# A change to a kernel

A Trainium2 kernel in raw Bass. Each change is traced through the code before it is run; then its result is given, and at the end why.

## The inputs

The reference program's inputs, by name, type and shape:

~~~text
x: float32 [6250, 160]
src: int32 [100000]
dst: int32 [100000]
edge_attr_10: float32 [100000, 10]
edge_attr_12: float32 [100000, 12]
edge_attr_3: float32 [100000, 3]
edge_attr_4: float32 [100000, 4]
edge_attr_64: float32 [100000, 64]
edge_attr_8: float32 [100000, 8]
node_vec1: float32 [6250, 1]
node_vec1_n2: float32 [6250, 1]
node_vec1_n3: float32 [6250, 1]
L0_gnn_W_sc0: float32 [64, 64]
L0_gnn_W_sc1: float32 [32, 32]
L0_gnn_W_l1_0: float32 [64, 64]
L0_gnn_W_l1_1: float32 [32, 32]
L0_gnn_W_fc1: float32 [12, 100]
L0_gnn_W_fc2: float32 [100, 192]
L0_gnn_W_l2_0: float32 [96, 64]
L0_gnn_W_l2_1: float32 [96, 32]
L1_gnn_Ws_sc_a: float32 [64, 64]
L1_gnn_Wv_sc_a: float32 [32, 32]
L1_gnn_Ws_sc_c: float32 [64, 64]
L1_gnn_Wv_sc_c: float32 [32, 32]
L1_gnn_Ws_l1_a: float32 [64, 64]
L1_gnn_Wv_l1_a: float32 [32, 32]
L1_gnn_Ws_l1_c: float32 [64, 64]
L1_gnn_Wv_l1_c: float32 [32, 32]
L1_gnn_W_fc1: float32 [10, 100]
L1_gnn_W_fc2: float32 [100, 192]
L1_gnn_Ws_l2_a: float32 [96, 96]
L1_gnn_Wv_l2_a: float32 [96, 96]
L1_gnn_Ws_l2_c: float32 [96, 96]
L1_gnn_Wv_l2_c: float32 [96, 96]
L1_gnn_Ws_l3: float32 [96, 64]
L1_gnn_Wv_l3: float32 [96, 32]
L2_gnn_W_skip0: float32 [64, 96]
L2_gnn_W_skip1: float32 [32, 32]
L2_gnn_W_nl0: float32 [64, 64]
L2_gnn_W_nl1: float32 [32, 32]
L2_gnn_W_fc1: float32 [64, 64]
L2_gnn_W_fc2: float32 [64, 224]
L2_gnn_W_out_s: float32 [96, 96]
L2_gnn_W_out_v: float32 [128, 32]
L3_gnn_sc_w0: float32 [64, 64]
L3_gnn_sc_w1: float32 [32, 32]
L3_gnn_lin1_w0: float32 [64, 64]
L3_gnn_lin1_w1: float32 [32, 32]
L3_gnn_fc_w1: float32 [8, 64]
L3_gnn_fc_w2: float32 [64, 192]
L3_gnn_lin2_w0: float32 [96, 64]
L3_gnn_lin2_w1: float32 [96, 32]
L3_gnn_lin3_w: float32 [96, 1]
~~~

## The kernel

This version passes the check below. Parts that the changes do not touch are left out, as marked.

~~~python
from contextlib import ExitStack
import numpy as np
import concourse.bass as bass
from concourse import mybir
F32 = mybir.dt.float32
I32 = mybir.dt.int32
BF16 = mybir.dt.bfloat16
U16 = mybir.dt.uint16
ALU = mybir.AluOpType
ACT = mybir.ActivationFunctionType
N = 6250
E = 100000
D = 160
BN = 123
NB = 51
NPAD = BN * NB
LAST = N - (NB - 1) * BN
EC = 782
EPAD = 128 * EC
NOKEY = NPAD - 1
G = 4
GE = 128 * G
NG = 252
ROWS = EPAD + GE
RA, RB = 36, 72
CHA, CHB = 34, 16
NCHA = EC // CHA
SB0, SB1 = 102, 144
SBU = (2, 0, 2, 0)
NT0 = 49
SLOOP = NT0 * sum(SBU)
assert SB0 + 2 * SLOOP + 2 * SB1 == EC and EC % CHA == 0
BLK, LAG = 4, 10
ND2, KT2 = 13, 3
NBK = -(-NB // BLK)
def chunks(c0, n):
    return [(c, min(CHB, c0 + n - c)) for c in range(c0, c0 + n, CHB)]
BCH = [chunks(0, SB0), chunks(SB0 + SLOOP, SB1), chunks(SB0 + 2 * SLOOP + SB1, SB1)]
BL0 = [SB0, SB0 + SLOOP + SB1]
MAGIC = 12582912.0
C_S, C_X = float(np.sin(np.pi / 8)), float(np.cos(np.pi / 8))
R3 = float(np.sqrt(3.0))
LAYERS = [
    dict(t="A", kf=12, c0=0, hid=100, wn=192, vb=96, ch=128, nch=3, scale=float(1 / np.sqrt(12.0)), fn=ACT.Silu),
    dict(t="A", kf=10, c0=12, hid=100, wn=192, vb=96, ch=128, nch=3, scale=1.0, fn=ACT.Silu),
    dict(t="B", kf=64, c0=0, hid=64, wn=224, vb=128, ch=120, nch=4, scale=1.0, fn=ACT.Relu),
    dict(t="A", kf=8, c0=22, hid=64, wn=192, vb=96, ch=128, nch=3, scale=float(1 / np.sqrt(8.0)), fn=ACT.Silu),
]
YC, SRCC, LOCC = 30, 34, 35
SHC, DSTC, LOCB, POSC = 64, 69, 70, 71
_INS = [
# ... lines 52 to 60 left out
def program(nc, A, out):
    ctx = ExitStack()
    with ctx:
        def sb(name, shape, dt=F32):
            return ctx.enter_context(nc.sbuf_tensor(name, shape, dt))
        def sem(name):
            return ctx.enter_context(nc.semaphore(name))
        TA = nc.dram_tensor("TA", (ROWS, RA), F32).ap()
        TB = nc.dram_tensor("TB", (ROWS, RB), F32).ap()
        PB = nc.dram_tensor("PB", (EPAD, RB - 64), F32).ap()
        HT = nc.dram_tensor("HT", (NPAD, D), F32).ap()
        SC = nc.dram_tensor("SC", (NPAD, 192), F32).ap()
        X = sb("X", [BN, NB, D])
        ACC = sb("ACC", [128, NB * 4 * BN])
        WK = sb("WK", [128, 11736])
        NP = WK[:, 8704:11736]
        PS = ctx.enter_context(nc.psum_tensor("PS", [128, 4096], F32))
        ident = sb("ident", [128, 128])
# ... lines 79 to 81 left out
        SA, SCC = sb("SA", [BN, NB]), sb("SCC", [BN, NB])
        STT = sb("STT", [BN, NB, 6])
        MV = sb("MV", [BN, NB, 2])
        VE, RS, NM = sb("VE", [BN, NB]), sb("RS", [BN, NB]), sb("NM", [BN, NB])
        ANG, KK, SN, CS = sb("ANG", [BN, NB]), sb("KK", [BN, NB]), sb("SN", [BN, NB]), sb("CS", [BN, NB])
        TI = [sb("TIA", [64, 256], I32), sb("TIB", [64, 256], I32)]
        BKO = [sb("BKOA", [128, 256]), sb("BKOB", [128, 256])]
        NIF = sb("NIF", [1, 1])
        NI = [sb("NIA", [1, 1], I32), sb("NIB", [1, 1], I32)]
        FLG = sb("FLG", [1, 1], I32)
        WS = [sb("WS0", [64, 128]), sb("WS1", [128, 128]), sb("WS2", [64, 160]), sb("WS3", [64, 128])]
        KV = [sb("KV0", [96, 192]), sb("KV1", [96, 2, 192]), sb("KV2", [96, 192]), sb("KV3", [96, 192])]
        F1 = [sb(f"F1_{l}", [p["kf"], p["hid"]]) for l, p in enumerate(LAYERS)]
        F2 = [sb(f"F2_{l}", [p["hid"], p["wn"]]) for l, p in enumerate(LAYERS)]
        OS = [ACC[0:96, 24000 + o:24000 + o + n] for o, n in ((0, 64), (64, 128), (192, 96), (288, 64))]
        OV = [ACC[0:p, 24352 + o:24352 + o + n] for o, n, p in ((0, 32, 96), (32, 64, 96), (96, 32, 128), (128, 32, 96))]
        OS[1], OV[1] = (t.rearrange("p (a n) -> p a n", a=2) for t in (OS[1], OV[1]))
        WO = [sb(f"WO{l}", [p["ch"], p["nch"], (160, 320, 192, 160)[l]]) for l, p in enumerate(LAYERS)]
        L3W = sb("L3W", [96, 1])
        ZERO = sb("ZERO", [128, 1])
        RSC = sb("RSC", [128, 2])
        def wk(a, n, p=128):
            return WK[0:p, a:a + n]
        keyA, keyB = wk(0, EC).bitcast(I32), wk(EC, EC).bitcast(I32)
        nxt = wk(2 * EC, EC).bitcast(I32)
# ... lines 107 to 110 left out
        PX = ACC[:, 0:EC * (RB - 64)].rearrange("p (c f) -> p c f", f=RB - 64)
# ... lines 112 to 117 left out
        LT, ONE = NP[:, 0:128], NP[:, 128:256]
        CNT, INC, OFF = (NP[:, 256 + i * NB:256 + (i + 1) * NB] for i in range(3))
        CF = NP[:, 410:411]
        GI, CMP, BASF = NP[:, 640:896], NP[0:NB, 896:1152], NP[:, 1152:1408]
        GRP, DD, DDB, NGF = NP[0:NB, 411:412], NP[0:NB, 412:413], NP[0:NB, 1408:1536], NP[0:1, 413:414]
        ICC = NP[0:NB, 414:415]
        at = 0
        def take(n, p=128):
            nonlocal at
            v = WK[0:p, at:at + n]
            at += n
            return v
        TT = [take(G * RB) for _ in range(4)]
        GB = [take(G * D).rearrange("p (t f) -> p t f", t=G) for _ in range(2)]
        ET = [take(GE) for _ in range(2)]
        HH = [take(GE) for _ in range(2)]
        OH = [take(G * BN).rearrange("p (t f) -> p t f", t=G) for _ in range(2)]
        MS = [take(G * 480) for _ in range(2)]
        tq = [take(G * 32).rearrange("p (t f) -> p t f", t=G) for _ in range(2)]
        tu = [take(G * 32).rearrange("p (t f) -> p t f", t=G) for _ in range(2)]
        ty = [take(G * 64).rearrange("p (t f) -> p t f", t=G) for _ in range(1)] * 2
        tt_ = [take(G * 64).rearrange("p (t f) -> p t f", t=G) for _ in range(1)] * 2
        tp = [take(G * 96).rearrange("p (t c f) -> p t c f", t=G, c=3) for _ in range(1)] * 2
        tw = take(G * 160).rearrange("p (t c f) -> p t c f", t=G, c=5)
        tx = take(G * 96).rearrange("p (t c f) -> p t c f", t=G, c=3)
        assert at <= 11736, at
        SL = [tw.rearrange("p t c f -> p (t c f)")[:, i * 2 * RB:(i + 1) * 2 * RB] for i in range(4)]
        stageM = [WK[:, 5464 + i * CHB * RB:5464 + (i + 1) * CHB * RB] for i in range(2)]
        h = [NP[0:BN, i * 160:(i + 1) * 160] for i in range(4)]
        hT = [NP[:, 640 + i * 384:1024 + i * 384].rearrange("p (a n) -> p a n", a=3) for i in range(2)]
        EV = [NP[0:BN, 1408 + i * 352:1760 + i * 352] for i in range(2)]
        SK = [NP[0:BN, 2112 + i * 192:2304 + i * 192] for i in range(2)]
        OUTB = WK[0:BN, 0:NB * D].rearrange("p (j d) -> p j d", j=NB)
        SB = 10
        SK3 = [WK[0:BN, NB * D + i * SB * D:NB * D + (i + 1) * SB * D].rearrange("p (j d) -> p j d", j=SB) for i in range(2)]
        OO = [WK[0:BN, 2432 + i * 192:2624 + i * 192] for i in range(2)]
        SG = [WK[0:BN, 2816 + i * 96:2912 + i * 96] for i in range(2)]
        FP = [WK[0:BN, 3008 + i * 160:3168 + i * 160] for i in range(2)]
        hz = [WK[0:BN, 3328 + i * 320:3648 + i * 320] for i in range(2)]
        RW = [NP[0:96, 1856 + i * 96:1952 + i * 96] for i in range(4)]
        RWT = [NP[0:96, 2368 + i * 96:2464 + i * 96] for i in range(4)]
        RW3s, RW3v = NP[0:96, 2880:2944], NP[0:96, 2944:2976]
        def bank(i, n=512, p=128):
            return PS[0:p, i * 512:i * 512 + n]
        psW = [PS[:, i * 1024:(i + 1) * 1024].rearrange("p (t f) -> p t f", t=G) for i in range(2)]
        psH, psT = bank(4), bank(5)
        psA = [bank(6), bank(7)]
        psN = [bank(0), bank(1)]
        psO = [bank(i) for i in (2, 3, 0, 1)]
        psC = [bank(4), bank(5)]
        nT, nR = [bank(4), bank(5)], [bank(6), bank(7)]
        s_key, s_x, s_ld, s_w, s_ws, s_sh = (sem(n) for n in ("s_key", "s_x", "s_ld", "s_w", "s_ws", "s_sh"))
        s_g, s_gm = sem("s_g"), sem("s_gm")
        s_d, s_a, s_p = sem("s_d"), sem("s_a"), sem("s_p")
        s_zf = sem("s_zf")
        s_cn, s_cp, s_pos, s_bk = sem("s_cn"), sem("s_cp"), sem("s_pos"), sem("s_bk")
        s_sq, s_sqd, s_shd = sem("s_sq"), sem("s_sqd"), sem("s_shd")
        s_fl, s_gc, s_gi, s_gd, s_gq, s_rk = (sem(n) for n in ("s_fl", "s_gc", "s_gi", "s_gd", "s_gq", "s_rk"))
        s_nx, s_tb, s_free, s_tab = sem("s_nx"), sem("s_tb"), sem("s_free"), sem("s_tab")
# ... lines 177 to 182 left out
        s_hd = [[sem(f"s_hd{l}{i}") for i in range(2)] for l in range(4)]
        s_oo, s_xo, s_wz, s_wo, s_pa, s_ox, s_tl = (sem(n) for n in ("s_oo", "s_xo", "s_wz", "s_wo", "s_pa", "s_ox", "s_tl"))
        s_sk = [[sem(f"s_sk{l}{i}") for i in range(2)] for l in (2, 3)]
        s_o, s_sg, s_hz = sem("s_o"), sem("s_sg"), sem("s_hz")
        s_an, s_sn = sem("s_an"), sem("s_sn")
        s_az, s_le, s_out = sem("s_az"), sem("s_le"), sem("s_out")
        s_go, s_pe, s_sp = sem("s_go"), sem("s_pe"), sem("s_sp")
        s_rt, s_rc, s_rp = sem("s_rt"), sem("s_rc"), sem("s_rp")
        class Edge:
            def __init__(self, l):
                self.L = [sem(f"e{l}_L{i}") for i in range(4)]
                self.G = [sem(f"e{l}_G{i}") for i in range(2)]
                self.T, self.E, self.F1, self.S, self.F2, self.M, self.A, self.V, self.D, self.N = (
                    sem(f"e{l}_{n}") for n in ("T", "E", "F1", "S", "F2", "M", "A", "V", "D", "N"))
        EG = [Edge(l) for l in range(4)]
        block = ctx.enter_context(nc.Block())
        NKEYS = 2
        loads = []
        def kron(l, a, col, W):
            t = KV[l][:, a, :] if l == 1 else KV[l][:, :]
            for c in range(3):
                loads.append((t[32 * c:32 * c + 32, col + 32 * c:col + 32 * c + 32], W))
        w = A
        loads += [(WS[0][:, 0:64], w["L0_gnn_W_l1_0"]), (WS[0][:, 64:128], w["L0_gnn_W_sc0"])]
# ... lines 207 to 227 left out
        places = []
        for l, p in enumerate(LAYERS):
            ns = 96 if l == 2 else 64
            for a in range(2 if l == 1 else 1):
                o_s = OS[l][:, a, :] if l == 1 else OS[l]
                o_v = OV[l][:, a, :] if l == 1 else OV[l]
                blocks = [(0, 96, a * 160, ns, o_s)]
                blocks += [(96 + c * p["vb"], p["vb"], a * 160 + ns + 32 * c, 32, o_v) for c in range(3)]
                for f0, m, col, nn, src in blocks:
                    for k in range(p["nch"]):
                        x0, x1 = max(f0, k * p["ch"]), min(f0 + m, (k + 1) * p["ch"])
                        if x0 < x1:
                            places.append((WO[l][x0 - k * p["ch"]:x1 - k * p["ch"], k, col:col + nn],
                                           src[x0 - f0:x1 - f0, :]))
        def ended(lo, t):
            j = t - 1 if lo == 2 else t
            return j // BLK if 0 <= j < NB and (j % BLK == BLK - 1 or j == NB - 1) else None
        def htile(l, j):
            return slice(j * BN, (j + 1) * BN)
        @block.sync
        def _(eng):
            eng.dma_start(keyA, A["keya"].rearrange("(p c) -> p c", p=128)).then_inc(s_key, 16)
            eng.dma_start(nxt, A["keyn"].rearrange("(p c) -> p c", p=128)).then_inc(s_nx, 16)
            eng.dma_start(keyB, A["keyb"].rearrange("(p c) -> p c", p=128)).then_inc(s_key, 16)
# ... lines 252 to 265 left out
            for c in range(0, EC, CHA):
                if k >= 2:
                    eng.wait_ge(s_free, k - 1)
                eng.dma_start(stage[k % 2][:, 0:CHA * RA], v[:, c * RA:(c + CHA) * RA]).then_inc(s_stg[k % 2], 16)
                k += 1
            eng.wait_ge(s_tb, 1)
            eng.dma_start(PB.rearrange("(p c) f -> p (c f)", p=128), ACC[:, 0:EC * (RB - 64)]).then_inc(s_px, 16)
            eng.wait_ge(s_px, 16)
            ev = A["eb"].rearrange("(p c) f -> p c f", p=128)
            pv = PB.rearrange("(p c) f -> p c f", p=128)
            def rows_b(t, c, m, sm):
                st = t[:, 0:m * RB].rearrange("p (c f) -> p c f", f=RB)
                eng.dma_start(st[:, :, 0:64], ev[:, c:c + m, :] if isinstance(c, int) else ev[:, bass.ds(c, m), :])\
                   .then_inc(sm, 16)
                eng.dma_start(st[:, :, 64:RB], pv[:, c:c + m, :] if isinstance(c, int) else pv[:, bass.ds(c, m), :])\
                   .then_inc(sm, 16)
# ... lines 282 to 289 left out
            def put(j):
                eng.wait_ge(s_xo, NB * 3 + j + 1)
                r = BN if j < NB - 1 else LAST
                eng.dma_start(out[j * BN:j * BN + r, :], X[0:r, j, :]).then_inc(s_out, 16)
            for l, p in enumerate(LAYERS):
                e, b = EG[l], 0 if p["t"] == "A" else 1
                R, T = (RA, TA) if b == 0 else (RB, TB)
# ... lines 297 to 300 left out
                if l:
                    eng.wait_ge(s_le, l)
                eng.wait_ge(s_bk, NKEYS)
                n = eng.value_load(NI[b][0:1, 0:1], min_val=NT0 + 1, max_val=NG // 4 - 1)
                def load(i, u):
                    eng.wait_ge(e.M, i * 4 + (u + 1))
                    if l == 2:
                        eng.wait_ge(e.N, i * 4 + (u + 1))
                    r = eng.value_load(TI[b][32:33, bass.ds(i * 4 + (u + 1), 1)], min_val=0, max_val=EPAD)
                    eng.dma_start(TT[u][:, 0:G * R], T[bass.ds(r, GE), :].rearrange("(p t) f -> p (t f)", t=G))\
                       .then_inc(e.L[u], 16)
                if l < 2:
                    def slot(i, u):
                        if not isinstance(i, int) or l:
                            eng.wait_ge(s_bs[u], i * (16 * SBU[u]) + 16 * SBU[u] * NT0 * l)
                            eng.sem_inc(s_sp, 1)
                        rows_b(SL[u], i * sum(SBU) + (BL0[l] + sum(SBU[:u])), SBU[u], s_bl[u])
                    for u in range(4):
                        load(0, u)
                    eng.wait_ge(s_xn, NB * (l + 1))
                    for i in range(2):
                        eng.wait_ge(s_hd[l][i], 16 * (NB - NB // 2 if i == 0 else NB // 2))
                    for u in (0, 2):
                        slot(0, u)
# ... lines 325 to 360 left out
        def _(eng):
# ... lines 362 to 369 left out
            eng.wait_ge(s_g, 8)
            eng.memset(ident[:, :], 0.0).then_inc(s_g, 1)
            eng.memset(LT, 1.0).then_inc(s_g, 1)
            eng.wait_ge(s_g, 10)
# ... lines 374 to 382 left out
            eng.iota(iota1[:, :], [[1, BN]], base=1, channel_multiplier=0,
                     allow_small_or_imprecise_dtypes=True).then_inc(s_g, 1)
            eng.iota(GI[:, :], [[1, 256]], base=-1, channel_multiplier=0,
                     allow_small_or_imprecise_dtypes=True).then_inc(s_gm, 1)
            k = 0
            def fill(st, sl):
                eng.tensor_copy(st[:, :, SRCC:SRCC + 1].bitcast(I32), keyB[:, sl].unsqueeze(2)).then_inc(s_prep, 1)
                eng.tensor_scalar(st[:, :, LOCC:LOCC + 1], keyA[:, sl].unsqueeze(2), 1.0, None, ALU.add).then_inc(s_prep, 1)
            def place(T, ps, st, sm):
                for q in range(st.shape[1]):
                    eng.indirect_dma_start(out=T[:, :], out_offset=bass.IndirectOffsetOnAxis(ap=ps(q), axis=0),
                                           in_=st[:, q, :], in_offset=None).then_inc(sm, 16)
# ... lines 395 to 438 left out
            for l, p in enumerate(LAYERS):
# ... lines 440 to 453 left out
                m = 32 if l >= 2 else 16
                eng.wait_ge(s_hd[l][0], m * (NB - NB // 2))
                eng.wait_ge(s_hd[l][1], m * (NB // 2))
                def gather(i, u):
                    idx = TT[u][:, 0:G * R].rearrange("p (t f) -> p t f", t=G)
                    eng.wait_ge(e.L[u], i * 16 + 16)
                    eng.wait_ge(e.M, i * 4 + (u + 3))
                    eng.sem_inc(s_go, 1)
                    for t in range(G):
                        eng.indirect_dma_start(
                            out=GB[u % 2][:, t, :], out_offset=None, in_=HT[:, :],
                            in_offset=bass.IndirectOffsetOnAxis(ap=idx[:, t, vc:vc + 1].bitcast(I32), axis=0))\
                           .then_inc(e.G[u % 2], 16)
                def scatter(i, u):
                    r = SBU[u]
                    st = SL[u][:, 0:r * RB].rearrange("p (c f) -> p c f", f=RB)
                    eng.wait_ge(s_bl[u], i * 32 + (32 * NT0 * l + 32))
                    eng.sem_inc(s_go, 1)
                    place(TB, lambda q: st[:, q, POSC:POSC + 1].bitcast(I32), st, s_bs[u])
# ... lines 473 to 482 left out
        def _(eng):
# ... lines 484 to 486 left out
            for b in range(NKEYS):
# ... lines 488 to 490 left out
                if b == 0:
                    eng.matmul(psO[1][:, 72:73], ONE, CF, start=True, stop=True)
                eng.matmul(psO[1][0:NB, 64:65], CNT, ONE[:, 0:1], start=True, stop=True).then_inc(s_cp, 1)
                eng.wait_ge(s_gc, b + 1)
                eng.matmul(psC[1][0:NB, 0:1], LT[0:NB, 0:NB], GRP, start=True, stop=True)
                eng.matmul(psC[1][:, 1:2], ONE[0:NB, :], GRP, start=True, stop=True).then_inc(s_gi, 1)
                eng.wait_ge(s_gd, b + 1)
                eng.matmul(psC[0][:, 0:256], ONE[0:NB, :], CMP, start=True, stop=True)
                eng.matmul(psC[0][:, 256:512], DDB, CMP, start=True, stop=True).then_inc(s_gq, 1)
            eng.wait_ge(s_w, 16 * len(loads))
            for i in range(4):
# ... lines 502 to 508 left out
            def phase(lo, ln):
# ... lines 510 to 564 left out
                if lo is not None:
                    eng.wait_ge(s_wo, 16 * len(places))
                if lo == 3:
                    for j in range(NB):
# ... lines 569 to 583 left out
            for l, p in enumerate(LAYERS):
# ... lines 585 to 588 left out
                R = RA if b == 0 else RB
# ... lines 590 to 593 left out
                def edge_t(i, u, d):
                    u2, c = (u + d) % 4, (u + d) // 4
                    ef = TT[u2][:, 0:G * R].rearrange("p (t f) -> p t f", t=G)
                    eng.wait_ge(e.L[u2], i * 16 + (16 * c + 16))
                    if not (isinstance(i, int) and i * 4 + u + d == 0):
                        eng.wait_ge(e.E, i * 4 + (u + d))
                    eng.sem_inc(s_pe, 1)
                    for t in range(G):
                        m = eng.transpose(psT[0:kf_, t * 128:(t + 1) * 128], ef[:, t, p["c0"]:p["c0"] + kf_], ident[:, :])
                    m.then_inc(e.T, 1)
                def edge_f1(i, u, d):
                    q = (u + d) % 2
                    eng.wait_ge(e.E, i * 4 + (u + d + 1))
                    if not (isinstance(i, int) and i * 4 + u + d == 0):
                        eng.wait_ge(e.S, i * 4 + (u + d))
                    eng.sem_inc(s_pe, 1)
                    eng.matmul(psH[0:hid, :], F1[l][:, :], ET[q][0:kf_, :], start=True, stop=True).then_inc(e.F1, 1)
                def edge_f2(i, u, d):
                    q = (u + d) % 2
                    eng.wait_ge(e.S, i * 4 + (u + d + 1))
                    eng.wait_ge(e.M, i * 4 + (u + d + 3))
                    for t in range(G):
                        m = eng.matmul(psW[q][:, t, 0:wn], HH[q][0:hid, t * 128:(t + 1) * 128], F2[l][:, :],
                                       start=True, stop=True)
                    m.then_inc(e.F2, 1)
                def edge_a(i, u):
                    q = u % 2
                    ms = MS[q][:, 0:G * nm].rearrange("p (t f) -> p t f", t=G)
                    eng.wait_ge(e.M, i * 4 + (u + 5))
                    if l == 2:
                        eng.wait_ge(e.N, i * 4 + (u + 5))
                    eng.wait_ge(e.V, i * 4 + (u + 1))
                    for k in range(nch):
                        for t in range(G):
                            m = eng.matmul(psA[q][0:ch, k * BN:(k + 1) * BN], ms[:, t, k * ch:(k + 1) * ch], OH[q][:, t, :],
                                           start=(t == 0), stop=(t == G - 1))
                    m.then_inc(e.A, 1)
# ... lines 631 to 636 left out
                eng.wait_ge(s_az, l + 1)
                eng.matmul(psA[1][0:ch, 0:nch * BN], ACC[0:1, 0:ch], ACC[0:1, 0:nch * BN], start=True, stop=True).then_inc(e.A, 1)
                with eng.Fori(0, n) as i:
                    for u in range(4):
                        edge_f2(i, u, 1)
                        edge_f1(i, u, 2)
                        edge_a(i, u)
                        edge_t(i, u, 3)
                eng.wait_ge(e.T, n * 4 + 3)
                eng.wait_ge(e.F1, n * 4 + 2)
                eng.wait_ge(e.F2, n * 4 + 1)
                eng.wait_ge(e.E, n * 4 + (2 if l == 2 else 3))
                eng.wait_ge(e.S, n * 4 + 2)
                eng.wait_ge(s_le, l + 1)
                phase(l, l + 1 if l < 3 else None)
        @block.scalar
        def _(eng):
            own = 0
            eng.wait_ge(s_sq, 1)
            eng.activation(bq, bq, ACT.Sqrt, scale=1.0 / 3.0).then_inc(s_sqd, 1)
            def phase(lo, ln):
                def root(k):
                    eng.wait_ge(s_ve, ln * NBK + k + 1)
                    sl = slice(k * BLK, min(NB, (k + 1) * BLK))
                    eng.activation(VE[:, sl], VE[:, sl], ACT.Sqrt).then_inc(s_sd, 1)
# ... lines 662 to 674 left out
                def evac(j):
                    base = ln * NB
                    eng.wait_ge(s_po, base + j + 1)
                    if j >= 2:
                        eng.wait_ge(s_hd[ln][j % 2], (32 if ln >= 2 else 16) * (j // 2))
                    if base + j >= 2:
                        eng.wait_ge(s_xn, base + j - 1)
                    w = 352 if ln == 2 else 320
                    eng.activation(EV[j % 2][:, 0:w], nR[j % 2][0:BN, 0:w], ACT.Copy,
                                   scale=Z1[:, j:j + 1] if ln in (0, 3) else 1.0).then_inc(s_ev, 1)
                def store(j):
                    eng.wait_ge(s_ev, ln * NB + j + 1)
                    eng.dma_start(HT[htile(ln, j), :], EV[j % 2][:, 0:160]).then_inc(s_hd[ln][j % 2], 16)
                    if ln >= 2:
                        k = 192 if ln == 2 else 160
                        eng.dma_start(SC[htile(ln, j), 0:k], EV[j % 2][:, 160:160 + k]).then_inc(s_hd[ln][j % 2], 16)
                def gate(j):
                    eng.wait_ge(s_o, j + 1)
                    if j >= 2:
                        eng.wait_ge(s_xo, 2 * NB + j - 1)
                    eng.activation(SG[j % 2], OO[j % 2][:, 0:96], ACT.Sigmoid).then_inc(s_sg, 1)
                def clear(j):
                    if j == 0:
                        eng.wait_ge(s_wz, 5)
                        if lo == 1:
                            a = NB * LAYERS[1]["nch"] * BN
                            eng.activation(ACC[:, a:], ZERO[:, :].to_broadcast([128, NB * BN]), ACT.Copy)
                    eng.wait_ge(s_oo, lo * NB + j + 1)
                    m = LAYERS[lo]["nch"] * BN
                    x = eng.activation(ACC[:, j * m:(j + 1) * m], ZERO[:, :].to_broadcast([128, m]), ACT.Copy)
                    if j == NB - 1:
                        x.then_inc(s_az, 1)
                def spare(j):
                    eng.wait_ge(s_oo, lo * NB + j + 1)
                    eng.activation(OUTB[:, j, :], psO[j % 4][0:BN, 0:160], ACT.Copy).then_inc(s_ox, 1)
                if lo == 3:
                    eng.wait_ge(s_tl, 1)
# ... lines 712 to 736 left out
            for l, p in enumerate(LAYERS):
                kf_, hid, vb = p["kf"], p["hid"], p["vb"]
                base = l * NB
                e, b = EG[l], 0 if p["t"] == "A" else 1
                eng.wait_ge(s_bk, NKEYS)
                n = eng.value_load(NI[b][0:1, 0:1], min_val=NT0 + 1, max_val=NG // 4 - 1)
                def edge_e(i, u, d):
                    eng.wait_ge(e.T, i * 4 + (u + d + 1))
                    if not (isinstance(i, int) and i * 4 + u + d < 2):
                        eng.wait_ge(e.F1, i * 4 + (u + d - 1))
                    eng.activation(ET[(u + d) % 2][0:kf_, :], psT[0:kf_, :], ACT.Copy).then_inc(e.E, 1)
                def edge_s(i, u, d):
                    eng.wait_ge(e.F1, i * 4 + (u + d + 1))
                    if not (isinstance(i, int) and i * 4 + u + d < 2):
                        eng.wait_ge(e.F2, i * 4 + (u + d - 1))
                    eng.activation(HH[(u + d) % 2][0:hid, :], psH[0:hid, :], p["fn"], scale=p["scale"]).then_inc(e.S, 1)
                if l == 2:
                    eng.sem_inc(e.N, 4)
                edge_e(0, 0, 0)
                edge_e(0, 0, 1)
                if l != 2:
                    edge_e(0, 0, 2)
                edge_s(0, 0, 0)
                edge_s(0, 0, 1)
                def edge_n(i, u):
                    q = u % 2
                    tb = TT[u][:, 0:G * RB].rearrange("p (t f) -> p t f", t=G)
                    m4 = MS[q][:, 0:G * 480].rearrange("p (t f) -> p t f", t=G)
                    eng.wait_ge(e.D, i * (4 * ND2) + (u * ND2 + KT2))
                    for t in range(G):
                        for c in range(3):
                            m = eng.activation(m4[:, t, 96 + 128 * c:160 + 128 * c], tt_[q][:, t, :], ACT.Copy,
                                               scale=tb[:, t, SHC + c:SHC + c + 1])
                    m.then_inc(e.N, 1)
                with eng.Fori(0, n) as i:
                    for u in range(4):
                        if l == 2:
                            edge_n(i, u)
                            edge_e(i, u, 2)
                            edge_s(i, u, 2)
                        else:
                            edge_s(i, u, 2)
                            edge_e(i, u, 3)
# ... lines 780 to 782 left out
        def _(eng):
            own = 0
            def v(ins):
                nonlocal own
                own += 1
                ins.then_inc(s_d, 1)
                return own
            def w_(k=None):
                eng.wait_ge(s_d, own if k is None else k)
# ... lines 792 to 794 left out
            def rank(ps, b, sm):
                k = 0
                v_ = 0
                for q in range(NB):
                    t = (cum, kf)[q % 2]
                    eng.tensor_tensor_scan(t, masks[:, q, :], z16, OFF[:, q:q + 1], ALU.add, ALU.add).then_inc(sm, 1)
                    v_ += 1
                    eng.wait_ge(sm, v_)
                    eng.copy_predicated(pos, masks[:, q, :].bitcast(U16), t).then_inc(sm, 1)
                    v_ += 1
                eng.wait_ge(sm, v_)
                eng.tensor_copy(ps, pos).then_inc(s_pos, 1)
# ... lines 807 to 893 left out
            def mul(t, c):
                v(eng.tensor_scalar(t, t, float(c), None, ALU.mult))
# ... lines 896 to 915 left out
            for a in range(2):
                v(eng.tensor_scalar(OS[1][:, a, :], psN[1][0:96, a * 96:a * 96 + 64], RSC[0:96, 0:1], C_X / 4, ALU.mult, ALU.mult))
                v(eng.tensor_scalar(OV[1][:, a, :], psN[1][0:96, a * 96 + 64:a * 96 + 96], C_X / 4, None, ALU.mult))
            eng.wait_ge(s_x, 64)
            v(eng.tensor_tensor(SA[:, :], Z1, Z3[:, :], ALU.mult))
            v(eng.tensor_tensor(SCC[:, :], Z2, Z3[:, :], ALU.mult))
            w_()
            eng.sem_inc(s_ws, 1)
            def phase(lo, ln):
                if ln is not None:
                    eng.sem_inc(EG[ln].M, 4)
                    eng.sem_inc(EG[ln].V, 1)
                    eng.sem_inc(EG[ln].A, 1)
                def stats(k):
                    js = range(k * BLK, min(NB, (k + 1) * BLK))
                    sl = slice(js[0], js[-1] + 1)
                    if lo is not None:
                        eng.wait_ge(s_xo, lo * NB + js[-1] + 1)
                    for j in js:
                        v(eng.bn_stats(STT[:, j, :], X[:, j, :]))
                    w_()
                    for j in js:
                        v(eng.bn_aggr(MV[:, j, :], STT[:, j, :]))
                    w_()
                    eng.tensor_scalar(VE[:, sl], MV[:, sl, 1], 1e-5, None, ALU.add).then_inc(s_ve, 1)
                def norm(k):
                    sl = slice(k * BLK, min(NB, (k + 1) * BLK))
                    eng.wait_ge(s_sd, ln * NBK + k + 1)
                    v(eng.reciprocal(RS[:, sl], VE[:, sl]))
                    w_()
                    eng.scalar_tensor_tensor(out=NM[:, sl], in0=MV[:, sl, 0], scalar=-1.0, in1=RS[:, sl],
                                             op0=ALU.mult, op1=ALU.mult).then_inc(s_st, 1)
                def hscale(j):
                    eng.wait_ge(s_h, NB + j + 1)
                    if j >= 2:
                        eng.wait_ge(s_tp, NB + j - 1)
                    for c0, m in ((0, 64), (64, 96)):
                        o = hz[j % 2][:, 2 * c0:2 * c0 + 2 * m].rearrange("p (a f) -> p a f", a=2)
                        x = eng.tensor_tensor(o, h[j % 4][:, c0:c0 + m].unsqueeze(1).to_broadcast([BN, 2, m]),
                                              ZZ[:, :, j:j + 1].to_broadcast([BN, 2, m]), ALU.mult)
                    x.then_inc(s_hz, 1)
                def hcopy(j):
                    base = ln * NB
                    eng.wait_ge(s_tp, base + j + 1)
                    if base + j >= 2:
                        eng.wait_ge(s_po, base + j - 1)
                    t, o = hT[j % 2], nT[j % 2].rearrange("p (a n) -> p a n", a=4)
                    r, a = (128, 3) if ln == 1 else (64, 2)
                    eng.tensor_copy(t[0:r, 0, 0:BN], o[0:r, 0, 0:BN])
                    eng.tensor_copy(t[0:96, 1:a, 0:BN], o[0:96, 1:a, 0:BN]).then_inc(s_ht, 1)
                def xnode(j):
                    eng.wait_ge(s_ev, ln * NB + j + 1)
                    if ln < 2:
                        eng.tensor_tensor(X[:, j, :], X[:, j, :], EV[j % 2][:, 160:320], ALU.add).then_inc(s_xn, 1)
                    else:
                        eng.sem_inc(s_xn, 1)
# ... lines 972 to 996 left out
                def fin2(j):
                    eng.wait_ge(s_sg, j + 1)
                    o, s, f = OO[j % 2], SG[j % 2], FP[j % 2]
                    v(eng.tensor_tensor(f[:, 0:64], o[:, 0:64], s[:, 0:64], ALU.mult))
                    v(eng.tensor_tensor(f[:, 64:160].rearrange("p (c w) -> p c w", c=3),
                                        o[:, 96:192].rearrange("p (c w) -> p c w", c=3),
                                        s[:, 64:96].unsqueeze(1).to_broadcast([BN, 3, 32]), ALU.mult))
                    w_()
                    eng.tensor_tensor(X[:, j, :], X[:, j, :], f, ALU.add).then_inc(s_xo, 1)
# ... lines 1006 to 1057 left out
            for l, p in enumerate(LAYERS):
                vb = p["vb"]
                nm = 96 + 3 * vb
                base = l * NB
                e, b = EG[l], 0 if p["t"] == "A" else 1
                R = RA if b == 0 else RB
                yc, lc = (YC, LOCC) if b == 0 else (SHC, LOCB)
                eng.wait_ge(s_az, l + 1)
                eng.wait_ge(s_bk, NKEYS)
                n = eng.value_load(NI[b][0:1, 0:1], min_val=NT0 + 1, max_val=NG // 4 - 1)
                ch, na = p["ch"], p["nch"] * BN
                acc = ACC[0:ch, 0:NB * na].rearrange("p (j f) -> p j f", j=NB)
                ND = 10 if l != 2 else ND2
                def bucket(i, u):
                    return eng.value_load(TI[b][0:1, bass.ds(i * 4 + u, 1)], min_val=0, max_val=NB - 1)
                def add(i, u, q, j):
                    eng.wait_ge(e.A, i * 4 + (u + 2))
                    eng.tensor_tensor(acc[:, bass.ds(j, 1), :], acc[:, bass.ds(j, 1), :],
                                      psA[q][0:ch, 0:na].unsqueeze(1), ALU.add).then_inc(e.V, 1)
                with eng.Fori(0, n) as i:
                    for u in range(4):
                        q = u % 2
                        tb = TT[u][:, 0:G * R].rearrange("p (t f) -> p t f", t=G)
                        m4 = MS[q][:, 0:G * nm].rearrange("p (t f) -> p t f", t=G)
                        mv = m4[:, :, 96:nm].rearrange("p t (c f) -> p t c f", c=3)
                        e0 = GB[q][:, :, 0:64]
                        e1 = GB[q][:, :, 64:160].rearrange("p t (c f) -> p t c f", c=3)
                        W = psW[q]
                        done = 0
                        def op(ins):
                            nonlocal done
                            ins.then_inc(e.D, 1)
                            done += 1
                            return done
                        def need(k):
                            eng.wait_ge(e.D, i * (4 * ND) + (u * ND + k))
                        y1 = tb[:, :, yc + 1:yc + 4] if l != 2 else tb[:, :, yc:yc + 3]
                        y1b = y1.unsqueeze(3)
                        eng.wait_ge(e.L[u], i * 16 + 16)
                        eng.wait_ge(e.A, i * 4 + (u + 1))
                        op(eng.scalar_tensor_tensor(out=OH[q], in0=iota1[:, :].unsqueeze(1).to_broadcast([128, G, BN]),
                                                    scalar=BKO[b][:, bass.ds(i * 4 + (u + 1), 1)],
                                                    in1=tb[:, :, lc:lc + 1].to_broadcast([128, G, BN]),
                                                    op0=ALU.add, op1=ALU.is_equal))
                        eng.wait_ge(e.G[q], i * 128 + (u // 2 * 64 + 64))
                        if l != 2:
                            y0 = tb[:, :, yc:yc + 1]
                            need(1)
                            kp = op(eng.tensor_tensor(tp[q], e1, y1b.to_broadcast([128, G, 3, 32]), ALU.mult))
                            ky = op(eng.tensor_tensor(ty[q], e0, y0.to_broadcast([128, G, 64]), ALU.mult))
                            eng.wait_ge(e.F2, i * 4 + (u + 1))
                            kt = op(eng.tensor_tensor(tt_[q], W[:, :, 64:128], e0, ALU.mult))
                            ku = op(eng.tensor_tensor(tu[q], W[:, :, 128:160], y0.to_broadcast([128, G, 32]), ALU.mult))
                            j = bucket(i, u)
                            need(kp)
                            kq = op(eng.tensor_tensor(tq[q], tp[q][:, :, 0, :], tp[q][:, :, 1, :], ALU.add))
                            need(ky)
                            op(eng.tensor_tensor(m4[:, :, 0:64], W[:, :, 0:64], ty[q], ALU.mult))
# ... lines 1116 to 1123 left out
                            op(eng.engine_nop()) if False else None
                            eng.tensor_tensor(mv[:, :, :, 64:96], tu[q].unsqueeze(2).to_broadcast([128, G, 3, 32]),
                                              e1, ALU.mult).then_inc(e.M, 1)
                        else:
                            need(1)
                            kp = op(eng.tensor_tensor(tp[q], e1, y1b.to_broadcast([128, G, 3, 32]), ALU.mult))
                            eng.wait_ge(e.F2, i * 4 + (u + 1))
                            eng.wait_ge(e.N, i * 4 + (u + 4))
                            kt = op(eng.tensor_tensor(tt_[q], W[:, :, 64:128], e0, ALU.mult))
                            assert kt == KT2
                            kw = op(eng.tensor_tensor(tw[:, :, 0:3, :], e1,
                                                      W[:, :, 192:224].unsqueeze(2).to_broadcast([128, G, 3, 32]), ALU.mult))
                            op(eng.tensor_tensor(m4[:, :, 0:64], W[:, :, 0:64], e0, ALU.mult))
                            j = bucket(i, u)
                            need(kp)
                            kq = op(eng.tensor_tensor(tq[q], tp[q][:, :, 0, :], tp[q][:, :, 1, :], ALU.add))
                            need(kw)
                            kx = op(eng.tensor_copy(tw[:, :, 3:5, :], tw[:, :, 0:2, :]))
                            need(kq)
                            kr = op(eng.tensor_tensor(tq[q], tq[q], tp[q][:, :, 2, :], ALU.add))
                            need(kx)
# ... lines 1145 to 1162 left out
                eng.wait_ge(e.V, n * 4 + 1)
                eng.wait_ge(e.F1, n * 4 + 2)
                eng.wait_ge(e.F2, n * 4 + 1)
                eng.wait_ge(e.T, n * 4 + 3)
                if l < 2:
                    for u in (0, 2):
                        eng.wait_ge(s_bs[u], 16 * SBU[u] * NT0 * (l + 1))
                eng.tensor_tensor(acc[:, bass.ds(j, 1), :], acc[:, bass.ds(j, 1), :],
                                  psA[1][0:ch, 0:na].unsqueeze(1), ALU.add).then_inc(s_le, 1)
                eng.wait_ge(s_le, l + 1)
                phase(l, l + 1 if l < 3 else None)
def kernel(**inputs):
# ... lines 1175 to 1179 left out
    def rows(t, n):
        return _np.concatenate([t, _np.zeros((n - t.shape[0],) + t.shape[1:], t.dtype)])
    def key(t):
        return _np.concatenate([t, _np.full((EPAD - E,), NOKEY, t.dtype)])
# ... lines 1184 to 1197 left out
    for name in _INS:
        t = host[name]
        arrays[f"in_{name}"] = t
        args[name] = nc.dram_tensor(f"in_{name}", t.shape, _mybir.dt.from_np(t.dtype), kind="ExternalInput").ap()
    o = nc.dram_tensor("out_0", (N, D), _mybir.dt.float32, kind="ExternalOutput").ap()
# ... lines 1203 to 1208 left out
~~~

## The check

Each version is built for the chip and then run in the instruction-level simulator with its race detector on. The run must end, and the outputs must be finite and agree with the reference within bounds. A version can fail by a data race, a semaphore race, a deadlock, NaN or inf, wrong values, a read of memory that it has not written, or a refusal by the build. The simulator fills memory that was never written with NaN and refuses most reads of bytes that still belong to an earlier tile.

## Change 1, to the kernel above

~~~diff
--- before.py
+++ after.py
@@ -31,7 +31,7 @@
 SLOOP = NT0 * sum(SBU)
 assert SB0 + 2 * SLOOP + 2 * SB1 == EC and EC % CHA == 0
 BLK, LAG = 4, 10
-ND2, KT2 = 13, 3
+ND_, KT = (10, 10, 13, 13), 3
 NBK = -(-NB // BLK)
 def chunks(c0, n):
     return [(c, min(CHB, c0 + n - c)) for c in range(c0, c0 + n, CHB)]
@@ -92,6 +92,10 @@
         WS = [sb("WS0", [64, 128]), sb("WS1", [128, 128]), sb("WS2", [64, 160]), sb("WS3", [64, 128])]
         KV = [sb("KV0", [96, 192]), sb("KV1", [96, 2, 192]), sb("KV2", [96, 192]), sb("KV3", [96, 192])]
         F1 = [sb(f"F1_{l}", [p["kf"], p["hid"]]) for l, p in enumerate(LAYERS)]
+        FB = sb("FB", [48, 64], BF16)
+        FP3 = [sb(f"FP3_{i}", [8, 64], BF16) for i in range(3)]
+        FR = sb("FR", [8, 64])
+        identb = sb("identb", [128, 128], BF16)
         F2 = [sb(f"F2_{l}", [p["hid"], p["wn"]]) for l, p in enumerate(LAYERS)]
         OS = [ACC[0:96, 24000 + o:24000 + o + n] for o, n in ((0, 64), (64, 128), (192, 96), (288, 64))]
         OV = [ACC[0:p, 24352 + o:24352 + o + n] for o, n, p in ((0, 32, 96), (32, 64, 96), (96, 32, 128), (128, 32, 96))]
@@ -141,6 +145,9 @@
         tw = take(G * 160).rearrange("p (t c f) -> p t c f", t=G, c=5)
         tx = take(G * 96).rearrange("p (t c f) -> p t c f", t=G, c=3)
         assert at <= 11736, at
+        twf = tw.rearrange("p t c f -> p (t c f)")
+        XS = [twf[:, i * 96:(i + 1) * 96].bitcast(BF16).rearrange("p (t f) -> p t f", t=G) for i in range(4)]
+        XR = twf[:, 384:416].rearrange("p (t f) -> p t f", t=G)
         SL = [tw.rearrange("p t c f -> p (t c f)")[:, i * 2 * RB:(i + 1) * 2 * RB] for i in range(4)]
         stageM = [WK[:, 5464 + i * CHB * RB:5464 + (i + 1) * CHB * RB] for i in range(2)]
         h = [NP[0:BN, i * 160:(i + 1) * 160] for i in range(4)]
@@ -161,6 +168,7 @@
             return PS[0:p, i * 512:i * 512 + n]
         psW = [PS[:, i * 1024:(i + 1) * 1024].rearrange("p (t f) -> p t f", t=G) for i in range(2)]
         psH, psT = bank(4), bank(5)
+        psTb = bank(5).bitcast(BF16)
         psA = [bank(6), bank(7)]
         psN = [bank(0), bank(1)]
         psO = [bank(i) for i in (2, 3, 0, 1)]
@@ -192,8 +200,8 @@
             def __init__(self, l):
                 self.L = [sem(f"e{l}_L{i}") for i in range(4)]
                 self.G = [sem(f"e{l}_G{i}") for i in range(2)]
-                self.T, self.E, self.F1, self.S, self.F2, self.M, self.A, self.V, self.D, self.N = (
-                    sem(f"e{l}_{n}") for n in ("T", "E", "F1", "S", "F2", "M", "A", "V", "D", "N"))
+                self.T, self.E, self.F1, self.S, self.F2, self.M, self.A, self.V, self.D, self.N, self.X = (
+                    sem(f"e{l}_{n}") for n in ("T", "E", "F1", "S", "F2", "M", "A", "V", "D", "N", "X"))
         EG = [Edge(l) for l in range(4)]
         block = ctx.enter_context(nc.Block())
         NKEYS = 2
@@ -242,6 +250,8 @@
         def ended(lo, t):
             j = t - 1 if lo == 2 else t
             return j // BLK if 0 <= j < NB and (j % BLK == BLK - 1 or j == NB - 1) else None
+        for i, k in enumerate((0, 1, 2, 0, 1, 0)):
+            places.append((FB[8 * i:8 * i + 8, :], FP3[k][:, :]))
         def htile(l, j):
             return slice(j * BN, (j + 1) * BN)
         @block.sync
@@ -304,7 +314,7 @@
                 n = eng.value_load(NI[b][0:1, 0:1], min_val=NT0 + 1, max_val=NG // 4 - 1)
                 def load(i, u):
                     eng.wait_ge(e.M, i * 4 + (u + 1))
-                    if l == 2:
+                    if l >= 2:
                         eng.wait_ge(e.N, i * 4 + (u + 1))
                     r = eng.value_load(TI[b][32:33, bass.ds(i * 4 + (u + 1), 1)], min_val=0, max_val=EPAD)
                     eng.dma_start(TT[u][:, 0:G * R], T[bass.ds(r, GE), :].rearrange("(p t) f -> p (t f)", t=G))\
@@ -597,8 +607,16 @@
                     eng.wait_ge(e.L[u2], i * 16 + (16 * c + 16))
                     if not (isinstance(i, int) and i * 4 + u + d == 0):
                         eng.wait_ge(e.E, i * 4 + (u + d))
+                    if l == 3:
+                        if d == 3:
+                            eng.wait_ge(e.D, i * (4 * ND_[3]) + (u + 1) * ND_[3])
+                        else:
+                            eng.wait_ge(e.X, 1)
                     eng.sem_inc(s_pe, 1)
                     for t in range(G):
+                        if l == 3:
+                            m = eng.transpose(psTb[0:48, t * 128:(t + 1) * 128], XS[u2][:, t, :], identb[:, :])
+                            continue
                         m = eng.transpose(psT[0:kf_, t * 128:(t + 1) * 128], ef[:, t, p["c0"]:p["c0"] + kf_], ident[:, :])
                     m.then_inc(e.T, 1)
                 def edge_f1(i, u, d):
@@ -607,7 +625,11 @@
                     if not (isinstance(i, int) and i * 4 + u + d == 0):
                         eng.wait_ge(e.S, i * 4 + (u + d))
                     eng.sem_inc(s_pe, 1)
-                    eng.matmul(psH[0:hid, :], F1[l][:, :], ET[q][0:kf_, :], start=True, stop=True).then_inc(e.F1, 1)
+                    if l == 3:
+                        m = eng.matmul(psH[0:hid, :], FB[:, :], ET[q].bitcast(BF16)[0:48, 0:GE], start=True, stop=True)
+                    else:
+                        m = eng.matmul(psH[0:hid, :], F1[l][:, :], ET[q][0:kf_, :], start=True, stop=True)
+                    m.then_inc(e.F1, 1)
                 def edge_f2(i, u, d):
                     q = (u + d) % 2
                     eng.wait_ge(e.S, i * 4 + (u + d + 1))
@@ -620,7 +642,7 @@
                     q = u % 2
                     ms = MS[q][:, 0:G * nm].rearrange("p (t f) -> p t f", t=G)
                     eng.wait_ge(e.M, i * 4 + (u + 5))
-                    if l == 2:
+                    if l >= 2:
                         eng.wait_ge(e.N, i * 4 + (u + 5))
                     eng.wait_ge(e.V, i * 4 + (u + 1))
                     for k in range(nch):
@@ -645,7 +667,7 @@
                 eng.wait_ge(e.T, n * 4 + 3)
                 eng.wait_ge(e.F1, n * 4 + 2)
                 eng.wait_ge(e.F2, n * 4 + 1)
-                eng.wait_ge(e.E, n * 4 + (2 if l == 2 else 3))
+                eng.wait_ge(e.E, n * 4 + (2 if l >= 2 else 3))
                 eng.wait_ge(e.S, n * 4 + 2)
                 eng.wait_ge(s_le, l + 1)
                 phase(l, l + 1 if l < 3 else None)
@@ -744,33 +766,38 @@
                     eng.wait_ge(e.T, i * 4 + (u + d + 1))
                     if not (isinstance(i, int) and i * 4 + u + d < 2):
                         eng.wait_ge(e.F1, i * 4 + (u + d - 1))
-                    eng.activation(ET[(u + d) % 2][0:kf_, :], psT[0:kf_, :], ACT.Copy).then_inc(e.E, 1)
+                    if l == 3:
+                        m = eng.activation(ET[(u + d) % 2].bitcast(BF16)[0:48, 0:GE], psTb[0:48, 0:GE], ACT.Copy)
+                    else:
+                        m = eng.activation(ET[(u + d) % 2][0:kf_, :], psT[0:kf_, :], ACT.Copy)
+                    m.then_inc(e.E, 1)
                 def edge_s(i, u, d):
                     eng.wait_ge(e.F1, i * 4 + (u + d + 1))
                     if not (isinstance(i, int) and i * 4 + u + d < 2):
                         eng.wait_ge(e.F2, i * 4 + (u + d - 1))
                     eng.activation(HH[(u + d) % 2][0:hid, :], psH[0:hid, :], p["fn"], scale=p["scale"]).then_inc(e.S, 1)
-                if l == 2:
+                if l >= 2:
                     eng.sem_inc(e.N, 4)
                 edge_e(0, 0, 0)
                 edge_e(0, 0, 1)
-                if l != 2:
+                if l < 2:
                     edge_e(0, 0, 2)
                 edge_s(0, 0, 0)
                 edge_s(0, 0, 1)
                 def edge_n(i, u):
                     q = u % 2
-                    tb = TT[u][:, 0:G * RB].rearrange("p (t f) -> p t f", t=G)
-                    m4 = MS[q][:, 0:G * 480].rearrange("p (t f) -> p t f", t=G)
-                    eng.wait_ge(e.D, i * (4 * ND2) + (u * ND2 + KT2))
+                    R, y1 = (RB, SHC) if l == 2 else (RA, YC + 1)
+                    tb = TT[u][:, 0:G * R].rearrange("p (t f) -> p t f", t=G)
+                    m4 = MS[q][:, 0:G * (96 + 3 * vb)].rearrange("p (t f) -> p t f", t=G)
+                    eng.wait_ge(e.D, i * (4 * ND_[l]) + (u * ND_[l] + KT))
                     for t in range(G):
                         for c in range(3):
-                            m = eng.activation(m4[:, t, 96 + 128 * c:160 + 128 * c], tt_[q][:, t, :], ACT.Copy,
-                                               scale=tb[:, t, SHC + c:SHC + c + 1])
+                            m = eng.activation(m4[:, t, 96 + vb * c:160 + vb * c], tt_[q][:, t, :], ACT.Copy,
+                                               scale=tb[:, t, y1 + c:y1 + c + 1])
                     m.then_inc(e.N, 1)
                 with eng.Fori(0, n) as i:
                     for u in range(4):
-                        if l == 2:
+                        if l >= 2:
                             edge_n(i, u)
                             edge_e(i, u, 2)
                             edge_s(i, u, 2)
@@ -919,6 +946,14 @@
             eng.wait_ge(s_x, 64)
             v(eng.tensor_tensor(SA[:, :], Z1, Z3[:, :], ALU.mult))
             v(eng.tensor_tensor(SCC[:, :], Z2, Z3[:, :], ALU.mult))
+            v(eng.tensor_copy(identb[:, :], ident[:, :]))
+            v(eng.tensor_copy(FP3[0][:, :], F1[3][:, :]))
+            w_()
+            v(eng.tensor_tensor(FR[:, :], F1[3][:, :], FP3[0][:, :], ALU.subtract))
+            w_()
+            v(eng.tensor_copy(FP3[1][:, :], FR[:, :]))
+            w_()
+            v(eng.tensor_tensor(FP3[2][:, :], FR[:, :], FP3[1][:, :], ALU.subtract))
             w_()
             eng.sem_inc(s_ws, 1)
             def phase(lo, ln):
@@ -1067,7 +1102,24 @@
                 n = eng.value_load(NI[b][0:1, 0:1], min_val=NT0 + 1, max_val=NG // 4 - 1)
                 ch, na = p["ch"], p["nch"] * BN
                 acc = ACC[0:ch, 0:NB * na].rearrange("p (j f) -> p j f", j=NB)
-                ND = 10 if l != 2 else ND2
+                ND = ND_[l]
+                def parts(u):
+                    ef = TT[u][:, 0:G * RA].rearrange("p (t f) -> p t f", t=G)[:, :, 22:30]
+                    x = XS[u]
+                    hh = x[:, :, 0:24].rearrange("p t (a f) -> p t a f", a=3)
+                    mm = x[:, :, 24:40].rearrange("p t (a f) -> p t a f", a=2)
+                    return (lambda: eng.tensor_copy(hh, ef.unsqueeze(2).to_broadcast([128, G, 3, 8])),
+                            lambda: eng.tensor_tensor(XR, ef, x[:, :, 0:8], ALU.subtract),
+                            (lambda: eng.tensor_copy(mm, XR.unsqueeze(2).to_broadcast([128, G, 2, 8])),
+                             lambda: eng.tensor_tensor(x[:, :, 40:48], XR, x[:, :, 24:32], ALU.subtract)))
+                if l == 3:
+                    for u in range(3):
+                        eng.wait_ge(e.L[u], 16)
+                        x0, x1, x2 = parts(u)
+                        for x in (x0, x1) + x2:
+                            v(x())
+                            w_()
+                    eng.sem_inc(e.X, 1)
                 def bucket(i, u):
                     return eng.value_load(TI[b][0:1, bass.ds(i * 4 + u, 1)], min_val=0, max_val=NB - 1)
                 def add(i, u, q, j):
@@ -1100,7 +1152,39 @@
                                                     in1=tb[:, :, lc:lc + 1].to_broadcast([128, G, BN]),
                                                     op0=ALU.add, op1=ALU.is_equal))
                         eng.wait_ge(e.G[q], i * 128 + (u // 2 * 64 + 64))
-                        if l != 2:
+                        if l == 3:
+                            y0 = tb[:, :, yc:yc + 1]
+                            u3 = (u + 3) % 4
+                            x0, x1, x2 = parts(u3)
+                            need(1)
+                            kp = op(eng.tensor_tensor(tp[q], e1, y1b.to_broadcast([128, G, 3, 32]), ALU.mult))
+                            eng.wait_ge(e.F2, i * 4 + (u + 1))
+                            eng.wait_ge(e.N, i * 4 + (u + 4))
+                            kt = op(eng.tensor_tensor(tt_[q], W[:, :, 64:128], e0, ALU.mult))
+                            assert kt == KT
+                            ky = op(eng.tensor_tensor(ty[q], e0, y0.to_broadcast([128, G, 64]), ALU.mult))
+                            ku = op(eng.tensor_tensor(tu[q], W[:, :, 128:160], y0.to_broadcast([128, G, 32]), ALU.mult))
+                            j = bucket(i, u)
+                            need(kp)
+                            kq = op(eng.tensor_tensor(tq[q], tp[q][:, :, 0, :], tp[q][:, :, 1, :], ALU.add))
+                            need(ky)
+                            op(eng.tensor_tensor(m4[:, :, 0:64], W[:, :, 0:64], ty[q], ALU.mult))
+                            need(kq)
+                            kr = op(eng.tensor_tensor(tq[q], tq[q], tp[q][:, :, 2, :], ALU.add))
+                            eng.wait_ge(e.L[u3], i * 16 + (16 * ((u + 3) // 4) + 16))
+                            eng.wait_ge(e.T, i * 4 + (u + 1))
+                            k0 = op(x0())
+                            need(kr)
+                            op(eng.tensor_tensor(m4[:, :, 64:96], W[:, :, 160:192], tq[q], ALU.mult))
+                            need(k0)
+                            k1 = op(x1())
+                            eng.tensor_tensor(mv[:, :, :, 64:96], tu[q].unsqueeze(2).to_broadcast([128, G, 3, 32]),
+                                              e1, ALU.mult).then_inc(e.M, 1)
+                            need(k1)
+                            k2 = op(x2[0]())
+                            need(k2)
+                            op(x2[1]())
+                        elif l != 2:
                             y0 = tb[:, :, yc:yc + 1]
                             need(1)
                             kp = op(eng.tensor_tensor(tp[q], e1, y1b.to_broadcast([128, G, 3, 32]), ALU.mult))
@@ -1130,7 +1214,7 @@
                             eng.wait_ge(e.F2, i * 4 + (u + 1))
                             eng.wait_ge(e.N, i * 4 + (u + 4))
                             kt = op(eng.tensor_tensor(tt_[q], W[:, :, 64:128], e0, ALU.mult))
-                            assert kt == KT2
+                            assert kt == KT
                             kw = op(eng.tensor_tensor(tw[:, :, 0:3, :], e1,
                                                       W[:, :, 192:224].unsqueeze(2).to_broadcast([128, G, 3, 32]), ALU.mult))
                             op(eng.tensor_tensor(m4[:, :, 0:64], W[:, :, 0:64], e0, ALU.mult))
~~~

### Trace

1. The hunks, in order.
- `ND2, KT2` become `ND_ = (10, 10, 13, 13)` and `KT = 3`.
- New SBUF tensors: `FB` [48,64], `FP3` 3×[8,64], `identb` (all bf16), `FR` fp32.
- `XS[0..3]` and `XR` are views of `tw`: floats 0..384 and 384..416.
- `psTb` is bank 5 as bf16, the bank of `psT`, `nT[1]` and `psC[1]`.
- One new semaphore `X` per layer.
- Six `places` copy `FP3[k]` into `FB`; `len(places)` feeds `s_wo`.
- `load` and `edge_a` wait on `e.N` for l ≥ 2.
- `edge_t`, l = 3: waits on `e.D` or `e.X`, transposes `XS[u2]` into `psTb`.
- `edge_f1`, l = 3: bf16 matmul `FB` × `ET`.
- Tensor tail: `e.E` target n·4+2 for l ≥ 2.
- Scalar: bf16 `edge_e`; layer 3 takes layer 2's order with `edge_n`.
- Vector setup: `identb`, `FP3`, `FR`.
- Vector: `parts`, a prologue raising `e.X`, a new l = 3 body.

2. How many `e.D` increments does the new body make? Counting `op`: OH 1, kp 2, kt 3, ky 4, ku 5, kq 6, `m4[0:64]` 7, kr 8, k0 9, `m4[64:96]` 10, k1 11, k2 12, `x2[1]` 13. This equals `ND_[3]`, and `kt == KT` holds. The `mv` product raises `e.M`, not `e.D`. Lines 1145 to 1162 are left out, so whether an `op` follows the branches is not shown; the l = 2 constant 13 is unchanged.

3. Is the split numerically right? `XS` columns per row: h,h,h (0:24), m,m (24:40), l (40:48). `FB` rows follow k = 0,1,2,0,1,0: H,M,L,H,M,H. The contraction gives hH+hM+hL+mH+mM+lH, all terms of the three-part product down to about 2^-16 relative. `ef` is columns 22:30, which is c0 = 22, kf = 8. `XS[i]` holds 96 floats = 192 bf16 = 4×48; `XR` holds 32 = 4×8; 416 ≤ 640. The arithmetic matches.

4. Are the operands legal? `psTb[0:48, t*128:(t+1)*128]` has unit step, even length and starts at byte 256·t. The Trainium skill, "PSUM — Partial Sum Buffer", states that a transpose writes the input dtype uncast and that 2-byte pairs land correctly in such aligned runs; it also allows ScalarE reads of any dtype. The matmul has K = 48, M = 64, N = 512 into bank 4 with `start=True`. Mixed fp32/bf16 vector inputs all start at partition 0. `FB` rows at offsets 8·i are written by DMA, bf16 to bf16, no cast.

5. Who writes `FB` and `identb` before use? Each `FP3`/`FR` step is followed by `w_()`, then `sem_inc(s_ws, 1)`. The tensor engine waits `s_wo ≥ 16*len(places)` in every phase with `lo` set, so before layer 3. The issue of `places` and the vector's waits for `F1[3]` and `ident` lie in lines left out.

6. Write g = 4i+u. Is `XS` ordered against the transposes? Vector iteration g writes `XS[(g+3)%4]`. The tensor `edge_t(i,u,3)` waits `e.D ≥ 52i + 13(u+1)` = 13(g+1): g = 0 needs 13, g = 5 needs 78, i.e. completion of `x2[1]` of iteration g. The slot's earlier reader is the transpose of group g−1, whose `e.T` count is g; the vector waits `e.T ≥ g+1` before `x0`. Groups 0..2 come from the prologue, with `w_()` after each step and then `e.X`. Both directions are ordered.

7. `XR` across iterations: k1 of g+1 overwrites what op 13 of g reads; `need(1)` at g+1 demands D ≥ 13(g+1)+1, which includes op 13. In the prologue `w_()` covers it. `tw` was last used by layer 2's vector code, which ends with `wait_ge(s_le, l + 1)` after its last instruction.

8. Can the new waits cycle? Vector g needs F2 ≥ g+1 (tensor g−1), N ≥ g+4 (scalar `edge_n` g−1), L of group g+3 (sync needs M and N ≥ g, with +4 offsets long met), T ≥ g+1. Tensor g: `edge_f2` needs M ≥ g+4 (vector g−1); `edge_f1` needs E ≥ g+3 (scalar g, after `edge_n(g)`, which needs D ≥ 13g+3); `edge_a` needs M, N ≥ g+5; `edge_t` needs D ≥ 13(g+1). Scalar `edge_e` at g needs T ≥ g+3, from tensor g−1. Every edge points backward. In the last trip the vector needs L[0..2] ≥ 16n+16, the same value `edge_t` already waited for with c = 1. Final E is 2+4n, matching the tail. The position of `add` is not shown; after the branch it waits A ≥ g+2 or less, met by `edge_a` ahead of `edge_t`.

9. Is `TT[u3]` safe from the next `load` while `parts` reads it? Group g+3 is read at vector g by k0 and k1. Its slot is reloaded with group g+7 after M ≥ g+8, vector iteration g+3. Covered. `edge_n` reads of `tb` are covered by the new `e.N` wait in `load`.

10. `tt_`, `ty`, `tp` are single buffers. kt at g+1 waits N ≥ g+5, so `edge_n(g)` has read `tt_`. `ty` and `tp` readers (ops 6 to 8) finish before `need(1)`. `edge_n` writes `m4` columns 96..160, 192..256, 288..352 of 384; the vector writes 0..96 and 160..192, 256..288, 352..384: disjoint and complete. Does `edge_n(g)` follow `edge_a(g−2)`'s read of `MS[q]`? The vector waits A ≥ g+1 before op 1, and the scalar waits D ≥ 13g+3.

11. The moved `e.M` increment. M is no longer on the last vector instruction: ops 12 and 13 follow it. They touch only `XR` and `XS`, which M does not guard. M's instruction follows ops 7 and 10 with no wait, so `edge_a`'s read of `m4[0:96]` and `edge_f2`'s overwrite of `psW` rest on same-queue order. The Trainium skill's PSUM page states that the VectorE queue is strict FIFO and that attached increments fire on completion; ops 7 and 10 precede in that queue.

12. Same-engine read-after-write: `tu[q]` is written by ku (op 5) and read by the `mv` product. No `need(ku)` appears, but `need(k0)` demands op 9 and all counts before it. `x1` reads `x[0:8]` after `need(k0)`; `x2[1]` reads `mm` after `need(k2)` and `XR` after `need(k1)`. `m4[64:96]` follows `need(kr)`.

13. Bank 5 between engines: transpose g+3 waits E ≥ g+3, the copy of group g+2; the copy waits T. In the tail, transpose 4n+2 is never copied, and the tensor waits T ≥ 4n+3. Semaphores grow by four; the full count is not shown. SBUF grows by about 1 KiB per partition (256+128+384+256 bytes); the total cannot be formed.

14. No printed line yields a fault. The riskiest new access is the transpose's read of `XS[u2]` against the vector's rewrite, closed by `wait_ge(e.D, i*(4*ND_[3]) + (u+1)*ND_[3])` and `wait_ge(e.T, i*4 + (u+1))`. Remaining doubt lies in SBUF space, the unseen tail after the branches and the unseen setup waits. The version is expected to pass.

Verdict before the run: it passes the check (chance of passing: 66 in 100).

### Result

The version failed with a data race.

~~~text
RaceCondition: Single-core race (core 0)
WRITE(WK) without proper synchronization with prior op READ(WK) that updates s_hd31 to 800, but this WRITE only waited on s_hd31 >= 768. The prior op is SDMA packets on HWDGE queue of Activation (qActDynamicHW) engines 0,1,2 (#303 on engine 0).
Prior Instruction I-12372 : ACT DMACopy out=[dt.float32@SC_set+1157184:[[192, 123], [1, 160]]] in=[dt.float32@WK_set+10624:[[11736, 123], [1, 160]]] queue=qActDynamicHW mode=Copy oob_is_err=True cce_op=AluOpType.bypass single_packet=False ant_dge_precooked=True  update:S[s_hd31]+=16
Current Instruction I-17178 : DVE TensorCopy wait:S[e3_L0]>=16 out=[dt.bfloat16@WK_set+21424:[[23472, 128], [48, 4], [1, 24]]] in=[dt.float32@WK_set+22:[[11736, 128], [36, 4], [0, 3], [1, 8]]]  update:S[s_d]++1
~~~

## Trying a fix

Instruction I-17178 is the vector prologue's first `x0` for layer 3. It writes `XS[0]`, WK columns 10712 to 10808 (bf16 offset 21424). I-12372 is `store`'s second DMA, which copies 160 columns of `EV[1]` from column 10624 into `SC` and raises s_hd31 to 800. They share columns 10712 to 10784. `evac(49)` waited for 32*24 = 768 before it refilled `EV[1]`, and the vector engine inherits only that count through `s_ev`; the last store is still reading. Layer 3's old body had nothing in `tw`, and its writes to `tp` and `tt_` follow `e.G`, behind the Pool's wait for all stores. The added prologue runs before that wait. It needs 32 * (NB // 2) = 800 before its first write. `EV[0]` ends at 10464, so `s_hd[3][0]` is not needed, and `XS[1]` onward and `XR` lie beyond the stored columns.

~~~diff
--- before.py
+++ after.py
@@ -1114,4 +1114,5 @@
                              lambda: eng.tensor_tensor(x[:, :, 40:48], XR, x[:, :, 24:32], ALU.subtract)))
                 if l == 3:
+                    eng.wait_ge(s_hd[3][1], 32 * (NB // 2))
                     for u in range(3):
                         eng.wait_ge(e.L[u], 16)
~~~

The wait counts all 25 pairs of stores from `EV[1]`, so their reads are over before any write to `XS`. Nothing raises this semaphore later, and the stores depend on no vector work of the layer 3 loop, so neither a semaphore race nor a cycle is expected. No space is added. The remaining risk is a second fault in the new loop, or in the final phase, where `SK3[1]` covers `XS` and its loads are gated in left-out lines. Chance of passing: 80 in 100.

The patched version passed the check.

The run confirms the wait on `s_hd[3][1]` and shows no second fault; the patched version was not run on a chip. It cures the fault. It gives up the overlap of the prologue with the last odd-tile stores. Moving `XS` and `XR` 72 floats on inside `tw` would avoid those bytes, untested. "Layer 3's old body had nothing in `tw`" rests partly on left-out lines.

## Why change 1 failed

The deciding rule, which follows from the Trainium skill's DMA page: a compute engine may rewrite a DMA's source once a wait, its own or one that it inherits, covers that DMA's full completion count; a smaller count does not show that the last transfer is over. In the passing kernel the printed layer 3 vector writes into `EV` bytes come after `e.G`, whose gathers the Pool issues after `wait_ge(s_hd[l][1], m * (NB // 2))`. On a chip (not run) a late store could carry bf16 pieces into tile 49's `SC` rows.

The trace in hindsight. Step 7 went wrong: "`tw` was last used by layer 2's vector code". It followed the name `tw` and assumed no other view covers those bytes. Step 3 checked only "416 ≤ 640", inside `tw`; no step placed `XS` in `WK`.

The printed code shows the sharing: `NP = WK[:, 8704:11736]` and `assert at <= 11736` let the last `take` buffers lie inside `NP`, and the sum of the `take` sizes places `XS[0]` (columns 10712 to 10808) wholly inside `EV[1]` (10464 to 10816), with 72 of its 96 columns among those that the last store reads. A further sign: for l < 2 the sync engine waits on `s_hd[l][i]` before `slot` writes `SL`, also a view of `tw`.

Step 6 closed the prologue on its readers only ("`w_()` after each step and then `e.X`") and never asked what guards its first write. Its "Both directions are ordered" holds for the transposes it asks about, but it does not cover the stores that read those bytes before that write. Step 14 thus named the wrong access as riskiest, and its "No printed line yields a fault" is false.

Two smaller slips did not cause the race. Step 8 calls the waits of the load of group g+3 "long met", though `load` needs M ≥ g+4, the `e.M` increment of vector iteration g−1. Step 11 says the `e.M` instruction follows op 7 with no wait, though `need(k0)` covers op 7 and, of the two, only op 10 rests on queue order. The count of 13 `e.D` increments in step 2 holds.

The patched version passed, so the doubts of step 14 about SBUF space, the unseen tail and the unseen setup waits hid no fault that this check finds.

To carry over. When a change carves a new view from a shared work buffer, compute its absolute offsets and list every other view over them, including DMA sources from the preceding phase. If its first write sits in a new prologue ahead of the loop's waits, check that a wait ahead of that write, its own or one that it inherits, covers those DMAs' full counts.
